# A change to a kernel

A Trainium2 kernel in Tile for eight cores. Each change is traced through the code before it is run; then its result is given, and at the end why.

## The inputs

From the reference program:

~~~python
kernel_name = 'mk_xattn_ffn_d1_seqx_r4_71cc5c'
~~~

The reference program's inputs, by name, type and shape, before any split over the cores:

~~~text
x: bfloat16 [4, 1024, 256]
ctx_768: bfloat16 [4, 64, 192]
L0_xattn_Wq: bfloat16 [256, 1024]
L0_xattn_Wk: bfloat16 [192, 1024]
L0_xattn_Wv: bfloat16 [192, 1024]
L0_xattn_Wo: bfloat16 [1024, 256]
L0_xattn_bo: bfloat16 [256]
L0_ffn_gate_w: bfloat16 [8, 256]
L0_ffn_gate_b: bfloat16 [8]
L0_ffn_w1: bfloat16 [8, 256, 352]
L0_ffn_b1: bfloat16 [8, 352]
L0_ffn_w3: bfloat16 [8, 256, 352]
L0_ffn_b3: bfloat16 [8, 352]
L0_ffn_w2: bfloat16 [8, 352, 256]
L0_ffn_b2: bfloat16 [8, 256]
L0_ffn_sw1: bfloat16 [256, 352]
L0_ffn_sb1: bfloat16 [352]
L0_ffn_sw3: bfloat16 [256, 352]
L0_ffn_sb3: bfloat16 [352]
L0_ffn_sw2: bfloat16 [352, 256]
L0_ffn_sb2: bfloat16 [256]
~~~

## The kernel

This version passes the check below. Lines that stand in the diff are not repeated here, as marked.

~~~python
import numpy as np
import ml_dtypes
import concourse.bass as bass
import concourse.tile as tile
from concourse import mybir
from concourse.kernels.custom_comms.mesh import tile_mesh_allgather_device
BF = mybir.dt.bfloat16
F32 = mybir.dt.float32
AF = mybir.ActivationFunctionType
OP = mybir.AluOpType
AX = mybir.AxisListType
D = 256
C = 192
NH = 16
NP = 8
E = 8
HE = 352
NT = 4
TOK = 512
NHALF = 2
# ... lines 21 to 49 stand in the diff
    with tc.sbuf_pool(name="wts", bufs=1) as wp, \
# ... lines 51 to 192 stand in the diff
                    p = 2 * q + i
# ... lines 194 to 256 stand in the diff
                for n, (src, k) in enumerate([(xn2T, 0), (xn2T, 1), (xloT, 0), (xloT, 1)]):
                    nc.tensor.matmul(pr[:, t, :], lhsT=src[hf][:, k, t * 128:(t + 1) * 128], rhs=gT[:, k, :], start=(n == 0), stop=(n == 3))
            mx = kp.tile([128, HT], F32, name="mx")
            nc.vector.tensor_reduce(mx[:], pr[:], AX.X, OP.max)
            lg = kp.tile([128, HT, E], F32, name="lg")
# ... lines 262 to 267 stand in the diff
            nc.vector.reciprocal(ri[:], sm[:])
            sc = kp.tile([128, HT, E], F32, name="sc")
# ... lines 270 to 340 stand in the diff
            nc.sync.dma_start(out=of[:, 2 * g:2 * g + 2, :], in_=every[:, 2 * g:2 * g + 2, :])
~~~

## The check

Each version is built for the chip and then run in the instruction-level simulator with its race detector on. The run must end, and the outputs must be finite and agree with the reference within bounds. A version can fail by a data race, a semaphore race, a deadlock, NaN or inf, wrong values, a read of memory that it has not written, or a refusal by the build. The simulator fills memory that was never written with NaN and refuses most reads of bytes that still belong to an earlier tile. Tile gives a tile its slot at its first write; tiles of one tag take their slots in the order in which the code first writes them, while other ready work may be reordered; a deadlock over slots is found when the kernel is built. The race detector takes semaphore waits and drains, with what follows from them, as order. Queue order serves between TensorE's matmuls and transposes, except in the row-tile case below; on another engine it does not order a compute instruction's write after an earlier compute instruction's read, whatever the distance. It also counts as data races, when nothing orders them, two engines on one PSUM bank and 32-partition quadrant, reads included; two matmuls from different row tiles of one tiling mode into one bank and quadrant; and two Pool instructions in which different Q7 cores both read or both write the same 16 partitions, the cores being counted from each operand's start partition. A wait on an engine's compute instruction covers its earlier compute instructions. Most reads of SBUF or PSUM bytes last written under another tensor's name are refused, padding included.

## Change 1, to the kernel above

~~~diff
--- before.py
+++ after.py
@@ -21,29 +21,38 @@
 HT = NT // NHALF
 HTOK = HT * 128
 NJ = 25
+EPS = 1e-5
 def input_shard_spec():
     return {
         "x": (("core_a", "core_b"), "hbm", None),
         "ctx_768": (("core_a", "core_b"), None, None),
     }
 def _consts():
-    a = np.zeros((128, 256), np.float32)
-    a[:, :128] = np.eye(128)
-    for p in range(NP):
-        a[:64, 128 + p * 16 + 2 * p] = 1.0
-        a[64:, 128 + p * 16 + 2 * p + 1] = 1.0
-    b = np.zeros((16, 2048), np.float32)
-    for p in range(NP):
-        b[2 * p, p * 128:p * 128 + 64] = 1.0
-        b[2 * p + 1, p * 128 + 64:p * 128 + 128] = 1.0
-    for e in range(E):
-        b[e, 1024 + e * 128:1024 + (e + 1) * 128] = 1.0
-    return a.astype(ml_dtypes.bfloat16), b.astype(ml_dtypes.bfloat16)
+    ident = np.eye(128, dtype=np.float32)
+    sel_d = np.zeros((128, 2, 2, 64), np.float32)
+    sel_r = np.zeros((128, NP, 64), np.float32)
+    sel_w = np.zeros((128, 4, 128), np.float32)
+    lo_mask = np.zeros((128, 1), np.float32)
+    for g in range(2):
+        for s in range(2):
+            for c in range(2):
+                p = 4 * g + 2 * s + c
+                sel_d[64 * c:64 * c + 64, g, s, p::8] = 1.0
+    for i in range(2):
+        for p in range(NP):
+            sel_r[64 * i + p, p, :] = 1.0
+            sel_r[64 * i + 8 + p, p, :] = 1.0
+        for q in range(4):
+            sel_w[64 * i + q, q, :] = 1.0
+        lo_mask[64 * i + 8:64 * i + 16] = 1.0
+    rest = np.concatenate([sel_d.reshape(128, -1), sel_r.reshape(128, -1), sel_w.reshape(128, -1)], axis=1)
+    return ident.astype(ml_dtypes.bfloat16), rest.astype(ml_dtypes.bfloat16), lo_mask
 def kernel(tc, ins, outs):
     nc = tc.nc
-    ca, cb = _consts()
-    ca_d = nc.inline_tensor(ca, name="const_a")
-    cb_d = nc.inline_tensor(cb, name="const_b")
+    c_id, c_rest, c_lo = _consts()
+    id_d = nc.inline_tensor(c_id, name="const_id")
+    rest_d = nc.inline_tensor(c_rest, name="const_rest")
+    lo_d = nc.inline_tensor(c_lo, name="const_lo")
     x_d = ins["x"]
     ctx_d = ins["ctx_768"]
     out = outs[0]
@@ -51,142 +60,162 @@
             tc.sbuf_pool(name="work", bufs=2) as kp, \
             tc.psum_pool(name="psum", bufs=1) as pp:
         def mm_tile(shape, dtype=F32, name="mm"):
-            return pp.tile(shape, dtype, name=name, tag="mm", bufs=6)
+            return pp.tile(shape, dtype, name=name, tag="mm", bufs=7)
         def wt(shape, dtype, name):
             return wp.tile(shape, dtype, name=name)
         ldma = nc.sync.dma_start
+        adma = nc.scalar.dma_start
         xs = wt([128, NT, D], BF, "xs")
-        cas = wt([128, 256], BF, "cas")
-        cbs = wt([16, 2048], BF, "cbs")
+        ident = wt([128, 128], BF, "ident")
+        rest = wt([128, 1280], BF, "rest")
+        lom = wt([128, 1], F32, "lom")
         ctxs = wt([64, C], BF, "ctxs")
         wk = wt([128, 2, 1024], BF, "wk")
         wv = wt([128, 2, 1024], BF, "wv")
         wq = wt([128, 2, 1024], BF, "wq")
         wo = wt([128, NP, D], BF, "wo")
-        ldma(out=ctxs[:], in_=ctx_d[0])
-        ldma(out=xs[:], in_=x_d[0].rearrange("(p t) d -> p t d", t=NT))
-        ldma(out=cas[:], in_=ca_d[:, :])
-        ldma(out=wk[:, 0, :], in_=ins["L0_xattn_Wk"][0:128, :])
+        xv = x_d[0].rearrange("(p t) d -> p t d", t=NT)
+        ldma(out=xs[:, 0:2, :], in_=xv[:, 0:2, :])
+        adma(out=ctxs[:], in_=ctx_d[0])
+        adma(out=ident[:], in_=id_d[:, :])
+        ldma(out=wq[:], in_=ins["L0_xattn_Wq"].rearrange("(k p) h -> p k h", p=128))
+        adma(out=xs[:, 2:4, :], in_=xv[:, 2:4, :])
+        adma(out=wk[:, 0, :], in_=ins["L0_xattn_Wk"][0:128, :])
         ldma(out=wk[0:64, 1, :], in_=ins["L0_xattn_Wk"][128:192, :])
-        ldma(out=wq[:], in_=ins["L0_xattn_Wq"].rearrange("(k p) h -> p k h", p=128))
-        ldma(out=cbs[:], in_=cb_d[:, :])
+        ldma(out=rest[:], in_=rest_d[:, :])
+        ldma(out=lom[:], in_=lo_d[:, :])
         ldma(out=wv[:, 0, :], in_=ins["L0_xattn_Wv"][0:128, :])
         ldma(out=wv[0:64, 1, :], in_=ins["L0_xattn_Wv"][128:192, :])
+        bob = wt([128, D], BF, "bob")
+        ldma(out=bob[:], in_=ins["L0_xattn_bo"][None, :].to_broadcast([128, D]))
         ldma(out=wo[:], in_=ins["L0_xattn_Wo"].rearrange("(k p) h -> p k h", p=128))
-        bos = wt([1, D], BF, "bos")
-        ldma(out=bos[:], in_=ins["L0_xattn_bo"][None, :])
+        gbb = wt([128, E], BF, "gbb")
+        ldma(out=gbb[:], in_=ins["L0_ffn_gate_b"][None, :].to_broadcast([128, E]))
         gw = wt([8, D], BF, "gw")
         ldma(out=gw[:], in_=ins["L0_ffn_gate_w"][:, :])
-        gb = wt([1, E], BF, "gb")
-        ldma(out=gb[:], in_=ins["L0_ffn_gate_b"][None, :])
+        nc.vector.memset(wk[64:128, 1, :], 0.0)
+        ktbd = wt([128, NP, 128], BF, "ktbd")
+        nc.gpsimd.memset(ktbd[:], 0.0)
+        warm = wt([128, 512], BF, "warm")
+        nc.vector.memset(warm[:], 0.0)
+        ctxT = wt([128, 2, 64], BF, "ctxT")
+        nc.vector.memset(ctxT[64:128, 1, :], 0.0)
+        nm = wt([128, NT, 2, 64], BF, "nm")
+        rw = wt([128, NT, 2, 64], BF, "rw")
         br = wt([64, 128], BF, "br")
-        nc.vector.memset(br[:], 0.0)
-        ldma(out=br[0:22, :], in_=ins["L0_ffn_b1"][:, :].flatten().rearrange("(t p) -> t p", p=128))
-        ldma(out=br[22:24, :], in_=ins["L0_ffn_sb1"][0:256].rearrange("(t p) -> t p", p=128))
-        ldma(out=br[24:25, 0:96], in_=ins["L0_ffn_sb1"][256:352][None, :])
-        ldma(out=br[25:47, :], in_=ins["L0_ffn_b3"][:, :].flatten().rearrange("(t p) -> t p", p=128))
-        ldma(out=br[47:49, :], in_=ins["L0_ffn_sb3"][0:256].rearrange("(t p) -> t p", p=128))
-        ldma(out=br[49:50, 0:96], in_=ins["L0_ffn_sb3"][256:352][None, :])
-        b2s = wt([8, D], BF, "b2s")
-        ldma(out=b2s[:], in_=ins["L0_ffn_b2"][:, :])
-        sb2s = wt([1, D], BF, "sb2s")
-        ldma(out=sb2s[:], in_=ins["L0_ffn_sb2"][None, :])
+        b2x = wt([128, D], BF, "b2x")
+        nc.scalar.preload_act_table_set("natural_log_exp_and_others")
         w1s = wt([128, 2, NJ * 128], BF, "w1s")
         w3s = wt([128, 2, NJ * 128], BF, "w3s")
         w2s = wt([128, NJ, D], BF, "w2s")
-        ldma(out=w3s[:, :, 2816:3168], in_=ins["L0_ffn_sw3"].rearrange("(k p) h -> p k h", p=128))
-        ldma(out=w1s[:, :, 2816:3168], in_=ins["L0_ffn_sw1"].rearrange("(k p) h -> p k h", p=128))
-        ldma(out=w2s[:, 22:24, :], in_=ins["L0_ffn_sw2"][0:256, :].rearrange("(k p) h -> p k h", p=128))
-        ldma(out=w2s[0:96, 24, :], in_=ins["L0_ffn_sw2"][256:352, :])
-        w2f = ins["L0_ffn_w2"][:, :, :].rearrange("e h d -> (e h) d").rearrange("(t p) d -> p t d", p=128)
-        for e in range(E):
-            for (src, dst) in (("L0_ffn_w3", w3s), ("L0_ffn_w1", w1s)):
-                ldma(out=dst[:, :, e * HE:(e + 1) * HE],
-                     in_=ins[src][e].rearrange("(k p) h -> p k h", p=128))
-            if e % 2 == 1:
-                lo, hi = [(0, 6), (6, 11), (11, 17), (17, 22)][e // 2]
-                ldma(out=w2s[:, lo:hi, :], in_=w2f[:, lo:hi, :])
-        ident = cas[:, 0:128]
-        ones = wt([1, 128], BF, "ones")
-        nc.vector.memset(ones[:], 1.0)
-        nhalf = wt([128, 4], F32, "nhalf")
-        nc.gpsimd.memset(nhalf[:], -0.5)
+        def ffn_loads():
+            ldma(out=w3s[:, :, 2816:3168], in_=ins["L0_ffn_sw3"].rearrange("(k p) h -> p k h", p=128))
+            ldma(out=w1s[:, :, 2816:3168], in_=ins["L0_ffn_sw1"].rearrange("(k p) h -> p k h", p=128))
+            ldma(out=w2s[:, 22:24, :], in_=ins["L0_ffn_sw2"][0:256, :].rearrange("(k p) h -> p k h", p=128))
+            ldma(out=w2s[0:96, 24, :], in_=ins["L0_ffn_sw2"][256:352, :])
+            ldma(out=br[0:22, :], in_=ins["L0_ffn_b1"][:, :].flatten().rearrange("(t p) -> t p", p=128))
+            ldma(out=br[22:24, :], in_=ins["L0_ffn_sb1"][0:256].rearrange("(t p) -> t p", p=128))
+            ldma(out=br[24:25, 0:96], in_=ins["L0_ffn_sb1"][256:352][None, :])
+            ldma(out=br[25:47, :], in_=ins["L0_ffn_b3"][:, :].flatten().rearrange("(t p) -> t p", p=128))
+            ldma(out=br[47:49, :], in_=ins["L0_ffn_sb3"][0:256].rearrange("(t p) -> t p", p=128))
+            ldma(out=br[49:50, 0:96], in_=ins["L0_ffn_sb3"][256:352][None, :])
+            w2f = ins["L0_ffn_w2"][:, :, :].rearrange("e h d -> (e h) d").rearrange("(t p) d -> p t d", p=128)
+            for e in range(E):
+                for (src, dst) in (("L0_ffn_w3", w3s), ("L0_ffn_w1", w1s)):
+                    ldma(out=dst[:, :, e * HE:(e + 1) * HE],
+                         in_=ins[src][e].rearrange("(k p) h -> p k h", p=128))
+                if e % 2 == 1:
+                    lo, hi = [(0, 6), (6, 11), (11, 17), (17, 22)][e // 2]
+                    ldma(out=w2s[:, lo:hi, :], in_=w2f[:, lo:hi, :])
+                if e == 1:
+                    for i in range(2):
+                        ldma(out=b2x[64 * i:64 * i + 4, :], in_=ins["L0_ffn_b2"][4 * i:4 * i + 4, :])
+                    ldma(out=b2x[4:5, :], in_=ins["L0_ffn_sb2"][None, :])
+        sel_d = rest[:, 0:256].rearrange("p (g s j) -> p g s j", g=2, s=2)
+        sel_r = rest[:, 256:768].rearrange("p (a j) -> p a j", a=NP)
+        sel_w = rest[:, 768:1280].rearrange("p (a j) -> p a j", a=4)
         ebase = wt([128, 16], F32, "ebase")
-        nc.gpsimd.memset(ebase[:], float(np.e))
-        ktbd = wt([128, NP, 128], BF, "ktbd")
-        vtbd = wt([128, NP, 128], BF, "vtbd")
-        nc.gpsimd.memset(ktbd[:], 0.0)
-        nc.gpsimd.memset(vtbd[:], 0.0)
-        nc.scalar.preload_act_table_set("natural_log_exp_and_others")
         def transpose(out_ap, in_ap, n):
-            nc.tensor.transpose(out_ap, in_ap, cas[0:n, 0:n])
-        ctxT = wt([128, 2, 64], BF, "ctxT")
-        pt = mm_tile([128, 2, 64], BF, "ptc")
-        transpose(pt[:, 0, :], ctxs[:, 0:128], 64)
-        transpose(pt[0:64, 1, :], ctxs[:, 128:192], 64)
-        nc.vector.tensor_copy(ctxT[:, 0, :], pt[:, 0, :])
-        nc.vector.tensor_copy(ctxT[0:64, 1, :], pt[0:64, 1, :])
-        def proj_bd(w, bd, name):
+            nc.tensor.transpose(out_ap, in_ap, ident[0:n, 0:n])
+        def warmup(n):
+            for _ in range(n):
+                pw = mm_tile([128, 512], F32, "pw")
+                nc.tensor.matmul(pw[:], lhsT=warm[:, 0:128], rhs=warm[:], start=True, stop=True)
+        def proj(w, name):
             ps = mm_tile([128, NP, 64], F32, name)
             for p in range(NP):
-                nc.tensor.matmul(ps[:, p, :], lhsT=w[:, 0, p * 128:(p + 1) * 128], rhs=ctxT[:, 0, :], start=True, stop=False)
-                nc.tensor.matmul(ps[:, p, :], lhsT=w[0:64, 1, p * 128:(p + 1) * 128], rhs=ctxT[0:64, 1, :], start=False, stop=True)
-            nc.scalar.copy(bd[0:64, :, 0:64], ps[0:64, :, :])
-            nc.vector.tensor_copy(bd[64:128, :, 64:128], ps[64:128, :, :])
-        eps = 1e-5
+                for k in range(2):
+                    nc.tensor.matmul(ps[:, p, :], lhsT=w[:, k, p * 128:(p + 1) * 128], rhs=ctxT[:, k, :], start=(k == 0), stop=(k == 1))
+            return ps
         def layernorm_stats(src, n, name):
             st = kp.tile([128, n, 6], F32, name=name + "_st")
             mv = kp.tile([128, n, 2], F32, name=name + "_mv")
-            ve = kp.tile([128, n], F32, name=name + "_ve")
             rs = kp.tile([128, n], F32, name=name + "_rs")
             for t in range(n):
                 nc.vector.bn_stats(st[:, t, :], src(t))
                 nc.vector.bn_aggr(mv[:, t, :], st[:, t, :])
-            nc.vector.tensor_scalar_add(ve[:], mv[:, :, 1], eps)
-            nc.gpsimd.tensor_tensor(rs[:], ve[:], nhalf[:, 0:n], OP.pow)
+            nc.gpsimd.tensor_scalar(rs[:], mv[:, :, 1], EPS, -0.5, OP.add, OP.pow)
             return mv, rs
-        proj_bd(wk, ktbd, "psk")
         gT = wt([128, 2, E], BF, "gT")
-        gbb = wt([128, E], F32, "gbb")
         bT = wt([128, 64], F32, "bT")
-        bmat = wt([128, NP, D], BF, "bmat")
-        def prep_b():
-            proj_bd(wv, vtbd, "psv")
-            for q in range(4):
-                ps = mm_tile([128, 2, D], F32, "psb")
-                for i in range(2):
-                    p = 2 * q + i
-                    nc.tensor.matmul(ps[:, i, :], lhsT=vtbd[:, p, :], rhs=wo[:, p, :], start=True, stop=True)
-                nc.scalar.copy(bmat[:, 2 * q:2 * q + 2, :], ps[:])
+        vT = wt([128, NP, 64], BF, "vT")
+        bmat = wt([128, 2, 2, 2, D], BF, "bmat")
+        xf = wt([128, NT, D], F32, "x1")
+        xnT = [wt([128, 2, HTOK], BF, "xnT%d" % h) for h in range(NHALF)]
+        xn2T = [wt([128, 2, HTOK], BF, "xn2T%d" % h) for h in range(NHALF)]
+        xloT = [wt([128, 2, HTOK], BF, "xloT%d" % h) for h in range(NHALF)]
+        qT = [wt([128, NP, HTOK], BF, "qT%d" % h) for h in range(NHALF)]
+        mT = [wt([128, HTOK], BF, "mT%d" % h) for h in range(NHALF)]
+        PT = [wt([128, 2, 2, 2, HTOK], BF, "PT%d" % h) for h in range(NHALF)]
+        PN = [wt([128, 2, 2, 2, HTOK], BF, "PN%d" % h) for h in range(NHALF)]
+        rT = [wt([128, HTOK], BF, "rT%d" % h) for h in range(NHALF)]
+        rwT = [wt([128, HTOK], BF, "rwT%d" % h) for h in range(NHALF)]
+        rwB = [wt([128, E, HTOK], BF, "rwB%d" % h) for h in range(NHALF)]
+        def ctx_t():
+            pt = mm_tile([128, 2, 64], BF, "ptc")
+            transpose(pt[:, 0, :], ctxs[:, 0:128], 64)
+            transpose(pt[0:64, 1, :], ctxs[:, 128:192], 64)
+            nc.vector.tensor_copy(ctxT[:, 0, :], pt[:, 0, :])
+            nc.vector.tensor_copy(ctxT[0:64, 1, :], pt[0:64, 1, :])
+        def prep_k():
+            ps = proj(wk, "psk")
+            nc.scalar.copy(ktbd[0:64, :, 0:64], ps[0:64, :, :])
+            nc.vector.tensor_copy(ktbd[64:128, :, 64:128], ps[64:128, :, :])
+        def prep_v():
+            ps = proj(wv, "psv")
+            nc.scalar.copy(vT[:], ps[:])
+        def prep_b(g):
+            ps = [mm_tile([128, 2, D], F32, "psb%d" % i) for i in range(2)]
+            for s in range(2):
+                for c in range(2):
+                    for i in range(2):
+                        p = 4 * g + 2 * s + c
+                        r = slice(64 * i, 64 * i + 64)
+                        nc.tensor.matmul(ps[i][64 * c:64 * c + 64, s, :], lhsT=vT[r, p, :], rhs=wo[r, p, :], start=True, stop=True)
+            for i in range(2):
+                nc.scalar.copy(bmat[:, g, i], ps[i][:])
         def prep_misc():
             pg = mm_tile([128, 2, E], BF, "pg")
             for k in range(2):
                 transpose(pg[:, k, :], gw[:, k * 128:(k + 1) * 128], 8)
             nc.vector.tensor_copy(gT[:], pg[:])
-            pgb = mm_tile([128, E], F32, "pgb")
-            nc.tensor.matmul(pgb[:], lhsT=ones[:], rhs=gb[:], start=True, stop=True)
-            nc.vector.tensor_copy(gbb[:], pgb[:])
+        def prep_bias():
             pb = mm_tile([128, 64], BF, "pb")
             transpose(pb[:], br[:], 64)
             nc.vector.tensor_copy(bT[:], pb[:])
-        xf = wt([128, NT, D], F32, "x1")
-        xnT = [wt([128, 2, HTOK], BF, "xnT%d" % h) for h in range(NHALF)]
-        xn2T = [wt([128, 2, HTOK], BF, "xn2T%d" % h) for h in range(NHALF)]
-        xloT = [wt([128, 2, HTOK], BF, "xloT%d" % h) for h in range(NHALF)]
-        qT = [wt([128, NP, HTOK], BF, "qT%d" % h) for h in range(NHALF)]
-        PT = [wt([128, NP, HTOK], BF, "PT%d" % h) for h in range(NHALF)]
-        PN = [wt([128, NP, HTOK], BF, "PN%d" % h) for h in range(NHALF)]
-        rwT = [wt([8, HTOK], BF, "rwT%d" % h) for h in range(NHALF)]
-        rwB = [wt([128, E, HTOK], BF, "rwB%d" % h) for h in range(NHALF)]
-        def attn_front(hf):
+        def ln1(hf):
             mv, rs = layernorm_stats(lambda t: xs[:, hf * HT + t, :], HT, "ln1")
             xn = kp.tile([128, HT, D], BF, name="xn")
+            for t in range(HT):
+                nc.vector.tensor_scalar(xn[:, t, :], xs[:, hf * HT + t, :], mv[:, t, 0:1], rs[:, t:t + 1], OP.subtract, OP.mult)
+            return xn
+        def ln1_t(hf, xn, eng):
             px = mm_tile([128, 2, HTOK], BF, "px")
             for t in range(HT):
-                nc.vector.tensor_scalar(xn[:, t, :], xs[:, hf * HT + t, :], mv[:, t, 0:1], rs[:, t:t + 1], OP.subtract, OP.mult)
                 for k in range(2):
                     transpose(px[:, k, t * 128:(t + 1) * 128], xn[:, t, k * 128:(k + 1) * 128], 128)
-            nc.vector.tensor_copy(xnT[hf][:], px[:])
+            eng(xnT[hf][:], px[:])
+        def q_proj(hf):
             for q in range(4):
                 ps = mm_tile([128, 2, HTOK], F32, "psq")
                 for i in range(2):
@@ -194,63 +223,86 @@
                     for k in range(2):
                         nc.tensor.matmul(ps[:, i, :], lhsT=wq[:, k, p * 128:(p + 1) * 128], rhs=xnT[hf][:, k, :], start=(k == 0), stop=(k == 1))
                 nc.scalar.copy(qT[hf][:, 2 * q:2 * q + 2, :], ps[:])
-            nm = kp.tile([128, HT, NH], BF, name="nm")
-            pm = mm_tile([16, HTOK], BF, "pm")
-            for t in range(HT):
+        def s_max(hf):
+            for g in range(2):
+                for t in range(HT):
+                    ps = mm_tile([128, 4, 2, 64], F32, "pss")
+                    for j in range(4):
+                        p = 4 * g + j
+                        nc.tensor.matmul(ps[:, j], lhsT=qT[hf][:, p, t * 128:(t + 1) * 128], rhs=ktbd[:, p, :], start=True, stop=True)
+                    nc.vector.tensor_reduce(nm[:, hf * HT + t, :, 4 * g:4 * g + 4], ps[:].rearrange("p j i k -> p i j k"), AX.X, OP.max, negate=True)
+        def m_t(hf):
+            pm = mm_tile([128, HTOK], BF, "pm")
+            for t in range(HT):
+                transpose(pm[:, t * 128:(t + 1) * 128], nm[:, hf * HT + t].rearrange("p i j -> p (i j)"), 128)
+            nc.vector.tensor_copy(mT[hf][:], pm[:])
+        def s_t(hf, g):
+            ps = [mm_tile([128, 2, HTOK], F32, "pst%d" % i) for i in range(2)]
+            for s in range(2):
+                for kind in range(2):
+                    for c in range(2):
+                        for i in range(2):
+                            p = 4 * g + 2 * s + c
+                            r = slice(64 * i, 64 * i + 64)
+                            o = ps[i][64 * c:64 * c + 64, s, :]
+                            if kind == 0:
+                                nc.tensor.matmul(o, lhsT=sel_r[r, p, :], rhs=mT[hf][r, :], start=True, stop=False)
+                            else:
+                                nc.tensor.matmul(o, lhsT=ktbd[r, p, r], rhs=qT[hf][r, p, :], start=False, stop=True)
+            for i in range(2):
+                nc.scalar.activation(PT[hf][:, g, i], ps[i][:], AF.Exp, scale=0.125)
+        def den(hf):
+            pd = mm_tile([128, HTOK], F32, "pd")
+            n = 0
+            for g in range(2):
+                for s in range(2):
+                    for i in range(2):
+                        nc.tensor.matmul(pd[64 * i:64 * i + 64, :], lhsT=sel_d[:, g, s, :], rhs=PT[hf][:, g, i, s, :], start=(n == 0), stop=(n == 3))
+                    n += 1
+            ld = kp.tile([128, HTOK], F32, name="ld")
+            nc.scalar.activation(ld[:], pd[:], AF.Ln)
+            r32 = kp.tile([128, HTOK], F32, name="r32")
+            nc.scalar.activation(r32[:], ld[:], AF.Exp, scale=-1.0)
+            hi = kp.tile([128, HTOK], BF, name="rhi")
+            nc.vector.tensor_scalar_mul(hi[:], r32[:], lom[:, 0:1])
+            nc.vector.tensor_tensor(rT[hf][:], r32[:], hi[:], OP.subtract)
+        def bcast(hf, g):
+            ps = [mm_tile([128, 2, HTOK], F32, "psr%d" % i) for i in range(2)]
+            for s in range(2):
+                for c in range(2):
+                    for i in range(2):
+                        p = 4 * g + 2 * s + c
+                        r = slice(64 * i, 64 * i + 64)
+                        nc.tensor.matmul(ps[i][64 * c:64 * c + 64, s, :], lhsT=sel_r[r, p, :], rhs=rT[hf][r, :], start=True, stop=True)
+            for i in range(2):
+                nc.vector.tensor_tensor(PN[hf][:, g, i], PT[hf][:, g, i], ps[i][:], OP.mult)
+        def y_out(hf):
+            py = mm_tile([128, HT, D], F32, "py")
+            for t in range(HT):
+                n = 0
                 for g in range(2):
-                    ps = mm_tile([128, 8, 64], F32, "pss")
-                    for i in range(4):
-                        p = 4 * g + i
-                        nc.tensor.matmul(ps[:, 2 * i:2 * i + 2, :], lhsT=qT[hf][:, p, t * 128:(t + 1) * 128], rhs=ktbd[:, p, :], start=True, stop=True)
-                    nc.vector.tensor_reduce(nm[:, t, 8 * g:8 * g + 8], ps[:], AX.X, OP.max, negate=True)
-                transpose(pm[:, t * 128:(t + 1) * 128], nm[:, t, :], 128)
-            mT = kp.tile([16, HTOK], BF, name="mT")
-            nc.vector.tensor_copy(mT[:], pm[:])
-            return mT
-        def attn_back(hf, mT):
-            for q in range(4):
-                ps = mm_tile([128, 2, HTOK], F32, "pst")
-                for i in range(2):
-                    p = 2 * q + i
-                    nc.tensor.matmul(ps[:, i, :], lhsT=ktbd[:, p, :], rhs=qT[hf][:, p, :], start=True, stop=False)
-                    nc.tensor.matmul(ps[:, i, :], lhsT=cbs[:, p * 128:(p + 1) * 128], rhs=mT[:], start=False, stop=True)
-                nc.scalar.activation(PT[hf][:, 2 * q:2 * q + 2, :], ps[:], AF.Exp, scale=0.125)
-            pd = mm_tile([16, HTOK], F32, "pd")
-            for p in range(NP):
-                nc.tensor.matmul(pd[:], lhsT=cas[:, 128 + p * 16:128 + (p + 1) * 16], rhs=PT[hf][:, p, :], start=(p == 0), stop=(p == NP - 1))
-            ld = kp.tile([16, HTOK], F32, name="ld")
-            nc.scalar.activation(ld[:], pd[:], AF.Ln)
-            rT = kp.tile([16, HTOK], BF, name="rT")
-            nc.scalar.activation(rT[:], ld[:], AF.Exp, scale=-1.0)
-            for q in range(4):
-                ps = mm_tile([128, 2, HTOK], F32, "psr")
-                for i in range(2):
-                    p = 2 * q + i
-                    nc.tensor.matmul(ps[:, i, :], lhsT=cbs[:, p * 128:(p + 1) * 128], rhs=rT[:], start=True, stop=True)
-                nc.vector.tensor_tensor(PN[hf][:, 2 * q:2 * q + 2, :], PT[hf][:, 2 * q:2 * q + 2, :], ps[:], OP.mult)
-            for t in range(HT):
-                py = mm_tile([128, D], F32, "py")
-                nc.tensor.matmul(py[:], lhsT=ones[:], rhs=bos[:], start=True, stop=False)
-                for p in range(NP):
-                    nc.tensor.matmul(py[:], lhsT=PN[hf][:, p, t * 128:(t + 1) * 128], rhs=bmat[:, p, :], start=False, stop=(p == NP - 1))
-                nc.vector.tensor_tensor(xf[:, hf * HT + t, :], py[:], xs[:, hf * HT + t, :], OP.add)
+                    for i in range(2):
+                        for s in range(2):
+                            nc.tensor.matmul(py[:, t, :], lhsT=PN[hf][:, g, i, s, t * 128:(t + 1) * 128], rhs=bmat[:, g, i, s, :], start=(n == 0), stop=(n == 7))
+                            n += 1
+            h = slice(hf * HT, hf * HT + HT)
+            nc.vector.tensor_tensor(xf[:, h, :], py[:], xf[:, h, :], OP.add)
         def ln2(hf):
             mv, rs = layernorm_stats(lambda t: xf[:, hf * HT + t, :], HT, "ln2")
+            xn = kp.tile([128, HT, D], F32, name="xn2")
+            hi = kp.tile([128, HT, D], BF, name="xhi")
+            lo = kp.tile([128, HT, D], BF, name="xlo")
+            for t in range(HT):
+                nc.vector.tensor_scalar(xn[:, t, :], xf[:, hf * HT + t, :], mv[:, t, 0:1], rs[:, t:t + 1], OP.subtract, OP.mult)
+                nc.scalar.copy(hi[:, t, :], xn[:, t, :])
+                nc.gpsimd.tensor_tensor(lo[:, t, :], xn[:, t, :], hi[:, t, :], OP.subtract)
+            return hi, lo
+        def ln2_t(hf, src, dst, eng):
             ph = mm_tile([128, 2, HTOK], BF, "ph")
-            pl = mm_tile([128, 2, HTOK], BF, "pl")
-            for t in range(HT):
-                xn = kp.tile([128, D], F32, name="xn2")
-                hi = kp.tile([128, D], BF, name="xhi")
-                lo = kp.tile([128, D], BF, name="xlo")
-                nc.vector.tensor_scalar(xn[:], xf[:, hf * HT + t, :], mv[:, t, 0:1], rs[:, t:t + 1], OP.subtract, OP.mult)
-                nc.vector.tensor_copy(hi[:], xn[:])
-                nc.gpsimd.tensor_tensor(lo[:], xn[:], hi[:], OP.subtract)
+            for t in range(HT):
                 for k in range(2):
-                    transpose(ph[:, k, t * 128:(t + 1) * 128], hi[:, k * 128:(k + 1) * 128], 128)
-                for k in range(2):
-                    transpose(pl[:, k, t * 128:(t + 1) * 128], lo[:, k * 128:(k + 1) * 128], 128)
-            nc.vector.tensor_copy(xn2T[hf][:], ph[:])
-            nc.vector.tensor_copy(xloT[hf][:], pl[:])
+                    transpose(ph[:, k, t * 128:(t + 1) * 128], src[:, t, k * 128:(k + 1) * 128], 128)
+            eng(dst[hf][:], ph[:])
         def router(hf):
             pr = mm_tile([128, HT, E], F32, "pr")
             for t in range(HT):
@@ -262,6 +314,7 @@
             nc.vector.tensor_tensor(lg[:], pr[:], mx[:].unsqueeze(2).to_broadcast([128, HT, E]), OP.subtract)
             ex = kp.tile([128, HT, E], F32, name="ex")
             nc.gpsimd.tensor_tensor(ex[:], ebase[:].rearrange("p (t e) -> p t e", t=HT), lg[:], OP.pow)
+            yield
             sm = kp.tile([128, HT], F32, name="sm")
             nc.vector.reduce_sum(sm[:], ex[:], AX.X)
             ri = kp.tile([128, HT], F32, name="ri")
@@ -270,71 +323,144 @@
             nc.vector.tensor_tensor(sc[:], ex[:], ri[:].unsqueeze(2).to_broadcast([128, HT, E]), OP.mult)
             bi = kp.tile([128, HT, E], F32, name="bi")
             nc.vector.tensor_tensor(bi[:], sc[:], gbb[:].unsqueeze(1).to_broadcast([128, HT, E]), OP.add)
-            rw = kp.tile([128, HT, E], BF, name="rw")
-            prw = mm_tile([8, HTOK], BF, "prw")
             for t in range(HT):
                 m8 = kp.tile([128, 8], F32, name="m8")
                 nc.vector.max(m8[:], bi[:, t, :])
-                nc.vector.scalar_tensor_tensor(rw[:, t, :], bi[:, t, :], m8[:, 1:2], sc[:, t, :], OP.is_ge, OP.mult)
-                transpose(prw[:, t * 128:(t + 1) * 128], rw[:, t, :], 128)
+                nc.vector.scalar_tensor_tensor(
+                    rw[:, hf * HT + t, :, 0:4], bi[:, t, :].rearrange("p (i q) -> p i q", i=2), m8[:, 1:2],
+                    sc[:, t, :].rearrange("p (i q) -> p i q", i=2), OP.is_ge, OP.mult)
+            yield
+            prw = mm_tile([128, HTOK], BF, "prw")
+            for t in range(HT):
+                transpose(prw[:, t * 128:(t + 1) * 128], rw[:, hf * HT + t].rearrange("p i j -> p (i j)"), 128)
             nc.vector.tensor_copy(rwT[hf][:], prw[:])
-            for q in range(4):
-                ps = mm_tile([128, 2, HTOK], F32, "psw")
+            yield
+            for r2 in range(2):
+                ps = [mm_tile([128, 2, HTOK], F32, "psw%d" % i) for i in range(2)]
+                for z in range(2):
+                    for i in range(2):
+                        r = slice(64 * i, 64 * i + 64)
+                        nc.tensor.matmul(ps[i][:, z, :], lhsT=sel_w[r, 2 * r2 + z, :], rhs=rwT[hf][r, :], start=True, stop=True)
                 for i in range(2):
-                    e = 2 * q + i
-                    nc.tensor.matmul(ps[:, i, :], lhsT=cbs[0:8, 1024 + e * 128:1024 + (e + 1) * 128], rhs=rwT[hf][:], start=True, stop=True)
-                nc.scalar.copy(rwB[hf][:, 2 * q:2 * q + 2, :], ps[:])
-        def ffn(hf, mid=None):
-            py = pp.tile([128, HT, D], F32, name="py2", tag="acc", bufs=2)
-            first = True
-            order = [22, 23, 24] + list(range(22))
-            for n, j in enumerate(order):
-                m = 96 if j == 24 else 128
-                c0 = j * 128
-                ab = mm_tile([128, 2, HTOK], F32, "ab")
-                for i, w in ((1, w3s), (0, w1s)):
-                    for k in range(2):
-                        nc.tensor.matmul(ab[0:m, i, :], lhsT=w[:, k, c0:c0 + m], rhs=xn2T[hf][:, k, :], start=(k == 0), stop=(k == 1))
-                u = kp.tile([128, HTOK], BF, name="u", bufs=3)
-                nc.scalar.activation(u[0:m], ab[0:m, 1, :], AF.Identity, bias=bT[0:m, 25 + j:26 + j])
-                v = kp.tile([128, HTOK], BF, name="v", bufs=3)
-                nc.vector.scalar_tensor_tensor(v[0:m], ab[0:m, 0, :], bT[0:m, j:j + 1], u[0:m], OP.add, OP.mult)
-                s = kp.tile([128, HTOK], BF, name="s", bufs=3)
-                nc.scalar.activation(s[0:m], v[0:m], AF.Silu)
-                if j < 22:
-                    w_ = kp.tile([128, HTOK], BF, name="w", bufs=3)
-                    p0 = 0
-                    while p0 < 128:
-                        e = (c0 + p0) // HE
-                        p1 = min(128, (e + 1) * HE - c0, 64 if p0 == 32 else 128)
-                        nc.vector.tensor_tensor(w_[p0:p1], s[p0:p1], rwB[hf][p0:p1, e, :], OP.mult)
-                        p0 = p1
-                else:
-                    w_ = s
-                for t in range(HT):
-                    nc.tensor.matmul(py[:, t, :], lhsT=w_[0:m, t * 128:(t + 1) * 128], rhs=w2s[0:m, j, :], start=first, stop=False, skip_group_check=True)
-                    first = False
-                if n == 2 and mid is not None:
-                    mid()
-            for t in range(HT):
-                nc.tensor.matmul(py[:, t, :], lhsT=ones[:], rhs=sb2s[:], start=False, stop=False, skip_group_check=True)
-                nc.tensor.matmul(py[:, t, :], lhsT=rwT[hf][:, t * 128:(t + 1) * 128], rhs=b2s[:], start=False, stop=(t == HT - 1), skip_group_check=True)
-            return py
+                    e0 = 4 * i + 2 * r2
+                    nc.scalar.copy(rwB[hf][:, e0:e0 + 2, :], ps[i][:])
+                yield
+        def ffn_a(hf, j):
+            m = 96 if j == 24 else 128
+            c0 = j * 128
+            ab = mm_tile([128, 2, HTOK], F32, "ab")
+            for i, w in ((1, w3s), (0, w1s)):
+                for k in range(2):
+                    nc.tensor.matmul(ab[0:m, i, :], lhsT=w[:, k, c0:c0 + m], rhs=xn2T[hf][:, k, :], start=(k == 0), stop=(k == 1))
+            u = kp.tile([128, HTOK], BF, name="u", bufs=3)
+            nc.scalar.activation(u[0:m], ab[0:m, 1, :], AF.Identity, bias=bT[0:m, 25 + j:26 + j])
+            v = kp.tile([128, HTOK], BF, name="v", bufs=3)
+            nc.vector.scalar_tensor_tensor(v[0:m], ab[0:m, 0, :], bT[0:m, j:j + 1], u[0:m], OP.add, OP.mult)
+            s = kp.tile([128, HTOK], BF, name="s", bufs=14)
+            nc.scalar.activation(s[0:m], v[0:m], AF.Silu)
+            return s
+        acc = {}
+        def ffn_b(hf, j, s, first, last):
+            m = 96 if j == 24 else 128
+            c0 = j * 128
+            if first:
+                acc[hf] = pp.tile([128, HT, D], F32, name="py2", tag="acc", bufs=1)
+            py = acc[hf]
+            w_ = s
+            if j < 22:
+                w_ = kp.tile([128, HTOK], BF, name="w", bufs=3)
+                p0 = 0
+                while p0 < 128:
+                    e = (c0 + p0) // HE
+                    p1 = min(128, (e + 1) * HE - c0, 64 if p0 == 32 else 128)
+                    nc.vector.tensor_tensor(w_[p0:p1], s[p0:p1], rwB[hf][p0:p1, e, :], OP.mult)
+                    p0 = p1
+            for t in range(HT):
+                nc.tensor.matmul(py[:, t, :], lhsT=w_[0:m, t * 128:(t + 1) * 128], rhs=w2s[0:m, j, :], start=first and t == 0, stop=last and t == HT - 1, skip_group_check=True)
+        def ffn_bias(hf):
+            for t in range(HT):
+                nc.tensor.matmul(acc[hf][:, t, :], lhsT=rwT[hf][:, t * 128:(t + 1) * 128], rhs=b2x[:], start=False, stop=False, skip_group_check=True)
         every = wp.tile([128, 8, NT * D], BF, name="every")
         mine = wp.tile([128, NT * D], BF, name="mine")
-        mT0 = attn_front(0)
-        prep_b()
-        attn_back(0, mT0)
-        mT1 = attn_front(1)
+        vcopy = nc.vector.tensor_copy
+        acopy = nc.scalar.copy
+        warmup(5)
+        xn0 = ln1(0)
+        ctx_t()
+        xn1 = ln1(1)
+        nc.gpsimd.memset(nm[:], 0.0)
+        for hf in range(NHALF):
+            h = slice(hf * HT, hf * HT + HT)
+            nc.gpsimd.tensor_tensor(xf[:, h, :], xs[:, h, :], bob[:].unsqueeze(1).to_broadcast([128, HT, D]), OP.add)
+        nc.gpsimd.memset(rw[:], 0.0)
+        nc.gpsimd.memset(rw[:, :, 0, 4:5], 1.0)
+        nc.gpsimd.memset(ebase[:], float(np.e))
+        ln1_t(0, xn0, vcopy)
+        nc.vector.memset(wv[64:128, 1, :], 0.0)
+        nc.vector.memset(br[:], 0.0)
+        nc.vector.memset(b2x[:], 0.0)
+        ffn_loads()
+        q_proj(0)
+        prep_k()
+        ln1_t(1, xn1, vcopy)
+        s_max(0)
+        q_proj(1)
+        m_t(0)
+        prep_v()
+        s_t(0, 0)
+        s_t(0, 1)
+        s_max(1)
+        prep_b(0)
+        prep_b(1)
+        den(0)
+        m_t(1)
+        s_t(1, 0)
+        s_t(1, 1)
+        bcast(0, 0)
+        bcast(0, 1)
+        den(1)
+        y_out(0)
+        hi0, lo0 = ln2(0)
+        bcast(1, 0)
+        bcast(1, 1)
+        ln2_t(0, hi0, xn2T, acopy)
         prep_misc()
-        attn_back(1, mT1)
-        ln2(0)
-        router(0)
-        ln2(1)
-        router(1)
-        for hf in range(NHALF):
-            py = ffn(hf)
-            nc.vector.tensor_tensor(mine[:, hf * HT * D:(hf + 1) * HT * D].rearrange("p (t d) -> p t d", t=HT), py[:], xf[:, hf * HT:(hf + 1) * HT, :], OP.add)
+        prep_bias()
+        y_out(1)
+        ln2_t(0, lo0, xloT, vcopy)
+        r0 = router(0)
+        next(r0)
+        hi1, lo1 = ln2(1)
+        def later(hf):
+            ln2_t(1, hi1, xn2T, acopy)
+            yield
+            ln2_t(1, lo1, xloT, vcopy)
+            yield
+            yield from router(1)
+        order = [(0, j) for j in [22, 23, 24] + list(range(22))] + [(1, j) for j in list(range(22)) + [22, 23, 24]]
+        queue = []
+        r1 = later(1)
+        done = {0: 0, 1: 0}
+        def drain():
+            hf, j, s = queue.pop(0)
+            ffn_b(hf, j, s, done[hf] == 0, done[hf] == 24)
+            done[hf] += 1
+            if done[hf] == 20:
+                ffn_bias(hf)
+            if done[hf] == 25:
+                h = slice(hf * HT, hf * HT + HT)
+                nc.vector.tensor_tensor(mine[:, hf * HT * D:(hf + 1) * HT * D].rearrange("p (t d) -> p t d", t=HT), acc[hf][:], xf[:, h, :], OP.add)
+        for n, (hf, j) in enumerate(order):
+            queue.append((hf, j, ffn_a(hf, j)))
+            if n >= 3:
+                next(r0, None)
+            if n >= 10:
+                next(r1, None)
+            lag = 9 if n < 14 else max(2, 9 - (n - 14) // 2)
+            while len(queue) > lag:
+                drain()
+        while queue:
+            drain()
         tile_mesh_allgather_device(tc, every[:], mine[:], "R p f -> S p R f", replica_groups=[list(range(8))])
         of = out[:, :, :].rearrange("b s d -> (b s) d").rearrange("(r p t) d -> p r (t d)", r=8, p=128)
         for g in range(4):
~~~

### Trace

1. Hunks in order.
- Constants: `ident`, `rest` (256+512+512 = 1280 columns) and `lo_mask` replace `ca` and `cb`.
- Pool: tag "mm" goes to 7 slots.
- Loads: split over `nc.sync` and `nc.scalar`; `bob` and `gbb` become broadcast loads; the FFN loads move into `ffn_loads()`.
- Layernorm: `rs` comes from one Pool `tensor_scalar`.
- Attention: K and V projection over 128 rows; `nm`, `mT`, `PT`, `PN`, `rT` and `bmat` get new layouts; 64-row matmuls write `ps[0]` and `ps[1]`.
- Router: becomes a generator; `rw` is `[128, NT, 2, 64]`.
- FFN: split into `ffn_a` and `ffn_b`, with "s" at 14 buffers and "acc" at 1.
- Main sequence: rewritten.

2. PSUM space: the largest "mm" tile is `[128, 2, 256]` F32, 2048 bytes, one bank. Seven of these and one "acc" make 8 banks, exactly the count. `pw` at 512 F32 is also one bank.

3. Row tiles. Question: do the 64-row matmuls from rows 0-63 and 64-127 meet in one bank? In `s_t`, `r = slice(64 * i, ...)` picks the row tile and `o = ps[i][64 * c:64 * c + 64, s, :]` picks the tile by the same i. Row tile 0 goes only to `ps[0]`, row tile 1 only to `ps[1]`, and live tiles lie in different banks. c selects partitions 0-63 or 64-127, which are different quadrants. `prep_b`, `bcast` and the router's `psw` use the same `ps[i]` rule. When a slot passes from row tile 0 to row tile 1, the earlier tile has a reader (activation, copy or multiply) that the new write must wait for. Only the `pw` tiles have no reader; their matmuls span the full array and are followed by other full-row work, so no two row tiles of one mode meet.

4. Written bits in `s_t`: for s=0, kind 0 starts c=0 and c=1 for each i, then kind 1 adds. For s=1, `start=True` clears the bits of the whole bank on those quadrants, but the s=0 columns are finished and data is not cleared. In `den`, n runs 0..3 over (g,s) and both i share one n, so each half of `pd` gets its own start at n=0 and stop at n=3. The halves are different quadrants. In `y_out`, t=0 finishes n=7 before t=1 starts. These groups close.

5. Max path values: `nm[..., i, 4g+j]` receives minus the max, with ps rearranged "p j i k -> p i j k", output `[128, 2, 4]`. The transposed row is 64i+p. `sel_r[64*i+p, p, :]` takes it, and `sel_r[64*i+8+p, p, :]` takes row 64i+8+p. Who writes columns 8..63? `nc.gpsimd.memset(nm[:], 0.0)` precedes `s_max`, so those rows are 0 and the sum is right.

6. Denominator: `PT[:, g, i, s]` holds pair p=4g+2s+c on partitions 64c.. . `sel_d[64c:64c+64, g, s, p::8]` sums those 64 rows into every column j with j%8=p. First trip g=s=0 gives p=0,1; the last, g=s=1, gives p=6,7. All 64 rows of each half are therefore positive before `AF.Ln`; no log of zero. `rT` on rows 64i+p is bf16 of r32, since `lom` is 0 there; on rows 64i+8+p it is r32 minus its bf16 rounding. `sel_r` adds both, a finer reciprocal than before.

7. Output product: `vT[r, p, :]` has head 2p+i, K=dims, M=context; `wo[r, p, :]` has the same dims. `ps[i][64c.., s]` becomes `bmat[:, g, i, s]`, which matches the partition and index order of `PN[:, g, i, s]`. Eight matmuls of 128 rows cover 16 heads. The bias is now in `xf` through Pool's `xs + bob`; `y_out` adds `py` with one PSUM input.

8. Unwritten bytes. `proj` reads 128 rows at k=1: rows 64..127 of `wk`, `wv` and `ctxT` have memsets, all placed before `prep_k` and `prep_v`. `br` and `b2x` are zeroed before `ffn_loads()`; `prep_bias` comes later. `xs` halves are both loaded, and `ln1(0)` needs only the first. `ktbd` is zeroed before the diagonal copies. The old names `cas`, `cbs`, `ones`, `nhalf` and `eps` have no remaining use in the printed code.

9. Router: `rw[:, t, :, 0:4]` gets e=4i+q at column 64i+q, with the rest zero and column 4 one. `sel_w[64i+q, q, :]` with q=2*r2+z gives e; `e0 = 4 * i + 2 * r2` agrees. Row 4 times `b2x[4]` adds `sb2` once; rows 64i+q meet `b2[4i+q]`. For r2=1, i=1: e0=6, last slices 6 and 7.

10. Does a generator run too late? `r0`: n=3 rw, n=4 `rwT`, n=5 and n=6 `rwB[0]`. The first drain is at n=9 with j=22; j=0 drains at n=12. `r1`: n=10 `xn2T[1]`, n=11 `xloT[1]`, n=12 to 16 router; `ffn_a(1, 0)` is at n=25. `ffn_bias(hf)` at 20 drained finds `rwT` written. No reader precedes its writer.

11. Slots: the queue peaks at 10 "s" tiles against 14. "w" tiles are consumed at once. "xn" has two live tiles in two buffers; "xhi" and "xlo" likewise. "acc" with one slot: the queue is FIFO, so `acc[1]` is first written after the 25th drain of hf=0 and the `mine` add, which need nothing later. Every "mm" tile depends only on earlier ones, so no slot cycle appears.

12. Accumulator: `start=first and t == 0` clears the whole bank at j=22 (hf 0) or j=0 (hf 1); both write 128 partitions, so t=1 overwrites where bits are clear. Stop comes at the 25th, t=1.

13. Operands: Pool touches no PSUM in `ln1`, `ln2` or the memsets, and every Pool operand starts at partition 0, so core assignment matches. `tensor_scalar` with add then pow follows the argument order used on Vector; Pool already ran pow as `tensor_tensor`, yet the Trainium skill does not say which ops `tensor_scalar` takes there, a small remaining doubt. Broadcast loads have a repeated source, which the Trainium skill's DMA page permits; dtypes are unchanged, so no cast. Vector inputs share start quadrants, the `w_` pieces included. The transposes write bf16 runs of even length from aligned offsets.

14. Space: the large buffers are about 38 KiB of FFN weights, 16 KiB `every`, and four 8 KiB groups; the "s" growth is about 5.5 KiB. The total is far below 208 KiB.

15. Weighing: no fault was followed to a failure. The riskiest new access is two row tiles writing PSUM at once, closed by `o = ps[i][64 * c:64 * c + 64, s, :]`; next is the padded selector rows, closed by `nc.gpsimd.memset(nm[:], 0.0)`. The forecast is a pass, with remaining doubt on Pool's op and on builder checks for 64-row tiles.

Verdict before the run: it passes the check (chance of passing: 83 in 100).

### Result

The version was refused by the build.

~~~text
AssertionError: tensor_scalar on nc.gpsimd: op0=add and op1=pow must each be one of bypass, add, subtract, mult, max, min, is_equal, is_gt, is_ge, is_le, is_lt, the Pool engine's TENSOR_SCALAR op set (neuron-cc: NCC_IXCG966 "Instruction engine check failed (Pool)"; a bit-vector op pair is a Vector-engine-only form there, NCC_IBIR766). not_equal and the bit-vector ops run on nc.vector.tensor_scalar; divide, pow, mod and abs_max on neither engine's tensor_scalar
~~~

## Trying a fix

The message names `op0=add` and `op1=pow` of a Pool `tensor_scalar`. Its only printed source is `nc.gpsimd.tensor_scalar(rs[:], mv[:, :, 1], EPS, -0.5, OP.add, OP.pow)` in `layernorm_stats`, first traced by `ln1(0)`. `add` is in the listed set; `pow` is not, and the message excludes it on Vector's `tensor_scalar` too. The change fused two instructions into this one. Step 13 doubted the op but weighed it as passing. A repair must form variance plus `EPS` and raise it to -0.5 by an accepted form. The kernel before the change used Vector `tensor_scalar_add`, then Pool `tensor_tensor` with `OP.pow` on a tile of -0.5; moving the fused line to Vector would not do. The one other printed `pow`, in `router`, is already `tensor_tensor`. No other Pool `tensor_scalar` is printed.

~~~diff
--- before.py
+++ after.py
@@ -95,4 +95,6 @@
         ldma(out=gw[:], in_=ins["L0_ffn_gate_w"][:, :])
         nc.vector.memset(wk[64:128, 1, :], 0.0)
+        nhalf = wt([128, 4], F32, "nhalf")
+        nc.gpsimd.memset(nhalf[:], -0.5)
         ktbd = wt([128, NP, 128], BF, "ktbd")
         nc.gpsimd.memset(ktbd[:], 0.0)
@@ -155,5 +157,7 @@
                 nc.vector.bn_stats(st[:, t, :], src(t))
                 nc.vector.bn_aggr(mv[:, t, :], st[:, t, :])
-            nc.gpsimd.tensor_scalar(rs[:], mv[:, :, 1], EPS, -0.5, OP.add, OP.pow)
+            ve = kp.tile([128, n], F32, name=name + "_ve")
+            nc.vector.tensor_scalar_add(ve[:], mv[:, :, 1], EPS)
+            nc.gpsimd.tensor_tensor(rs[:], ve[:], nhalf[:, 0:n], OP.pow)
             return mv, rs
         gT = wt([128, 2, E], BF, "gT")
~~~

No Pool `tensor_scalar` remains, and both replacement instructions passed in the first kernel. `nhalf` is written before `ln1(0)` and has 4 columns against n=2. It adds 16 bytes per partition, and the `_ve` tags take two small buffers each, so space stays ample. Every `ve` is consumed at once, so no slot cycle arises. The remaining risk is a second fault in the rewritten attention or router that the build had not reached, chiefly the 64-row matmuls. Chance of passing: 77 in 100.

The patched version passed the check.

The pass confirms that the refused instruction was the only fault the check found; the 64-row matmuls that the forecast worried about built and ran clean. The patched version was not run on a chip. The patch cures the fault for the check and adds no order beyond what its data needs. It gives up the one-instruction Pool form and restores `nhalf`. The `EPS` add might also stay on Pool, since `add` is accepted there; no run tested that.

## Why change 1 failed

The set of allowed ALU operations belongs to an instruction on an engine, not to the engine alone; the build's message is the source of the rule. Before the change the exponent was a second tensor, `nhalf`, and the `EPS` addition stood in a Vector instruction of its own, so the power never entered a scalar instruction.

On a chip. The build refuses this version, so no program exists and nothing reaches a chip.

On a chip. The build refuses this version, so no program exists and nothing reaches a chip.

The trace in hindsight. Step 13 reached the deciding line and passed over it. It noted that "Pool already ran pow as `tensor_tensor`" and left "a small remaining doubt" in place of a finding. That an operation is accepted in one instruction form says nothing about another form on the same engine. The printed code gave a warning: the removed lines kept a constant tile, `nhalf`, and a separate `tensor_scalar_add`, where one scalar instruction would have been shorter. The router likewise keeps a tile `ebase` filled with e, and its power too is a `tensor_tensor`. That pattern does not state the rule, but it made the new form the riskiest point, ahead of the row tiles that step 15 named.

Step 3 says that the `pw` matmuls are followed by other full-row work. The next TensorE work in the code is `ctx_t`, whose transposes contract over the 64 partitions of `ctxs`. The step's conclusion stands: five `pw` tiles, `ptc` and `px` fill the seven "mm" slots, so the first work to reuse a `pw` slot is `psq` of `q_proj`, which is full-row.

Step 14's list of large buffers is loose: `w1s`, `w3s` and `w2s` take 12800 bytes each, 37.5 KiB together, but `wk`, `wv`, `wq` and `wo` at 4 KiB each are not named. The room left is still wide.

To carry over. When a change puts an ALU op into another instruction form or onto another engine, as when two instructions are fused into one `tensor_scalar`, check each op against the set allowed for that instruction on that engine; `pow` accepted in a Pool `tensor_tensor` is no evidence for `tensor_scalar`.
